# A change to a kernel

A Trainium2 kernel in raw Bass. Each change is traced through the code before it is run; then its result is given, and at the end why.

## The inputs

From the reference program:

~~~python
kernel_name = 'mk_pixart_resid_d1_seqx_r8_b65e8d'
~~~

The reference program's inputs, by name, type and shape:

~~~text
x: float32 [4, 512, 128]
ctx_1024: float32 [4, 77, 128]
condB_tau: float32 [4]
fside_BxS2_0: float32 [4, 77]
L0_xcond_Wq: float32 [128, 128]
L0_xcond_bq: float32 [128]
L0_xcond_Wk: float32 [128, 128]
L0_xcond_bk: float32 [128]
L0_xcond_Wv: float32 [128, 128]
L0_xcond_bv: float32 [128]
L0_xcond_Wo: float32 [128, 128]
L0_xcond_bo: float32 [128]
L0_ffn_expert_sel: float32 [64, 128]
L0_ffn_keys: float32 [64, 128, 128]
L0_ffn_values: float32 [64, 128, 128]
~~~

## The kernel

This version passes the check below. Parts that the changes do not touch are left out, as marked.

~~~python
from contextlib import ExitStack
import concourse.bass as bass
from concourse import mybir
F32 = mybir.dt.float32
BF16 = mybir.dt.bfloat16
F32R = mybir.dt.float32r
I32 = mybir.dt.int32
U32 = mybir.dt.uint32
ALU = mybir.AluOpType
ACT = mybir.ActivationFunctionType
AX = mybir.AxisListType
P = 128
B, L, D = 4, 512, 128
S = 77
H, E = 16, 8
HG = 4
NG = H // HG
R = HG * S
TR = R - 2 * P
RP = 2 * P + P // 2
UP = 5
NU = NG // 2 * UP
HR = HG * E
T = L // P
NT = B * T
NE, TOPK = 64, 4
GROUP = (2, 2)
FIRST = [sum(GROUP[:i]) for i in range(len(GROUP) + 1)]
TG = [T * g for g in GROUP]
CAP = [t * TOPK + NE for t in TG]
TILE0 = [sum(CAP[:i]) for i in range(len(GROUP) + 1)]
CH = 4
NCH = TILE0[-1] // CH
POOL = [i for i, g in enumerate(GROUP) for _ in range(g)]
UNIT = [n - FIRST[i] for n, i in enumerate(POOL)]
FULL = [TILE0[i] + ((u + 1) * T * P * TOPK - NE) // P + NE for i, u in zip(POOL, UNIT)]
UN = 4
VC = HG * E + HG
OC = 2 * VC
CNT = T * NE + NE
SCALE = 1.0 / float(E) ** 0.5
EPS = 1e-5
ZW = 4
def block_kernel(nc, x, ctx_in, tau, fside, Wq, bq, Wk, bk, Wv, bv, Wo, bo, esel, keys, values, out, xs, ys):
    xf = x.rearrange("b l d -> (b l) d")
    of = out.rearrange("b l d -> (b l) d")
    with ExitStack() as stack:
        def sb(name, shape, dt=F32):
            return stack.enter_context(nc.sbuf_tensor(name, shape, dt))
        def sem(name):
            return stack.enter_context(nc.semaphore(name))
# ... lines 52 to 106 left out
        PT = [sb(f"PT{k}", [P, NU, L]) for k in range(2)]
# ... lines 108 to 124 left out
        OH = sb("OH", [P, T, TOPK, NE], BF16)
# ... lines 126 to 166 left out
        early = [pt1[:, j * CH * P:(j + 1) * CH * P] for j in (NU - 2, NU - 1)]
        late = [xn1[:].rearrange("p t d -> p (t d)"), xnT[:]]
        prods = [[z.rearrange("p (t k e) -> p t k e", k=TOPK, e=NE) for z in (late if n == B - 1 else early)]
                 for n in range(B)]
        free = [pt0[:, t * TOPK * D:(t + 1) * TOPK * D] for t in range(8)]
# ... lines 172 to 179 left out
        psA = stack.enter_context(nc.psum_tensor("psA", [P, NG, 512], F32))
        psB = [stack.enter_context(nc.psum_tensor(f"psB{k}", [P, 512], F32)) for k in range(2)]
        psO = stack.enter_context(nc.psum_tensor("psO", [P, 512], F32))
        psM = stack.enter_context(nc.psum_tensor("psM", [P, 512], F32))
# ... lines 184 to 318 left out
        def at(m, d=0):
            return m[0] + (m[1] + d)
        def numbers(engine, m, chunks):
            _, vals = nc.values_load_multi_w_load_instructions(
                etab[0:1, bass.ds(at(m) * CH, chunks * CH)], engines=(engine,), min_val=0, max_val=NE - 1,
                skip_runtime_bounds_check_because="the table's values are capped where it is written")
            return [vals[c * CH:(c + 1) * CH] for c in range(chunks)]
        block = stack.enter_context(nc.Block())
        def load_rows(sp, m, k):
            sp.dma_start(xg[k], xs[bass.ds(at(m) * (CH * P), CH * P), :].rearrange("(p a) d -> p a d", p=P)
                         ).then_inc(xg_in[k], 16)
        def store_rows(sp, m, k):
            sp.wait_ge(g_y_sb, at(m, 1))
            sp.dma_start(ys[bass.ds(at(m) * (CH * P), CH * P), :].rearrange("(p a) d -> p a d", p=P),
                         yb[k].rearrange("p (a d) -> p a d", a=CH)).then_inc(y_out[k], 16)
        @block.sync
        def _(sp):
# ... lines 336 to 342 left out
            sp.dma_start(sel_nat, esel).then_inc(late_in, 16)
            with nc.allow_non_contiguous_dma(reason="broadcast rows, small"):
                sp.dma_start(bv_bc[:], bv.rearrange("(a d) -> a d", a=1).broadcast_to([P, D])).then_inc(late_in, 16)
                sp.dma_start(bo_bc[:], bo.rearrange("(a d) -> a d", a=1).broadcast_to([P, D])).then_inc(late_in, 16)
# ... lines 347 to 355 left out
            for g in range(len(GROUP)):
# ... lines 357 to 369 left out
                hi = TILE0[g + 1] // CH - UN
                with sp.Fori(lo // UN, hi // UN) as r:
                    for k in range(UN):
                        sp.wait_ge(g_xT_ps, r * UN + (k + 1))
                        load_rows(sp, (r * UN, k + UN), k)
                        store_rows(sp, (r * UN, k), k % 2)
            for k in range(UN):
                store_rows(sp, (0, NCH - UN + k), k % 2)
            with sp.Fori(0, NT // 2) as r:
                t0 = r * 2
                for k in range(2):
# ... lines 381 to 385 left out
        def _(pool):
# ... lines 387 to 441 left out
            def rstd1(n):
                if n:
                    pool.wait_ge(xn1_ready, n)
                rstd(n, nmean1, ve1, rs1, nm1, ve_done, ln1_rstd, nm1_done)
            def rstd2(n):
                if n:
                    pool.wait_ge(xn2_done, n)
                rstd(n, nmean2, ve2, rs2, nm2, ve2_done, ln2_rstd, nm2_done)
            def add_bo(n):
                pool.wait_ge(xn1_ready, n + 1)
                pool.wait_ge(late_in, 16 * 4)
                g.tensor_tensor(x_sb[:, n * T:(n + 1) * T, :], x_sb[:, n * T:(n + 1) * T, :],
                                bo_bc[:].rearrange("p d -> p () d").broadcast_to([P, T, D]), ALU.add
                                ).then_inc(xb_ready, 1)
            scatters = []
            def scatter(count):
                for _ in range(min(count, len(scatters))):
                    j = scatters.pop(0)
                    g.indirect_dma_start(out=xs[:, :], out_offset=bass.IndirectOffsetOnAxis(ap=slots[:, j:j + 1], axis=0),
                                         in_=xn2_sb[:, j // TOPK, :], in_offset=None).then_inc(scattered[j // (TG[0] * TOPK)], 16)
            def take_slots(n):
                pool.wait_ge(slots_done, n + 1)
                pool.wait_ge(xn2_done, n + 1)
                pool.wait_ge(zeroed[POOL[n]], 16 * CAP[POOL[n]] // ZW)
                scatters.extend(n * T * TOPK + j for j in range(T * TOPK))
            def spread_values(b):
                pool.wait_ge(vt_sb, b + 1)
                if b >= 2:
                    pool.wait_ge(o_ps, 2 * (b - 1))
                vb = Vb[b % 2]
                for p in range(NG // 2):
                    for a in range(2):
                        cols = slice((p + 2 * a) * HR, (p + 2 * a + 1) * HR)
                        v0, tail = UP * p + 2 * a, UP * p + UP - 1
                        g.tensor_tensor(vb[:, v0:v0 + 2, a * VC:a * VC + HR].rearrange("p c (h e) -> p c h e", h=HG),
                                        vt[:, b, 0:2, cols].rearrange("p c (h e) -> p c h e", h=HG),
                                        vmask[:, 0:2, :].rearrange("p c h -> p c h ()").broadcast_to([P, 2, HG, E]),
                                        ALU.mult)
                        ins = g.tensor_tensor(vb[:, tail:tail + 1, a * VC:a * VC + HR].rearrange("p c (h e) -> p c h e", h=HG),
                                              vt[:, b, 2:3, cols].rearrange("p c (h e) -> p c h e", h=HG),
                                              vmask[:, 2 + a:3 + a, :].rearrange("p c h -> p c h ()"
                                                                                 ).broadcast_to([P, 1, HG, E]), ALU.mult)
                ins.then_inc(vb_set, 1)
# ... lines 485 to 487 left out
                            base=0, channel_multiplier=1).then_inc(vm0_set, 1)
            g.affine_select(out=vm1[:], in_=onev[:, 0, :], pattern=[[-S, HG]], compare_op=ALU.is_ge, fill=0.0,
                            base=P + P // 2, channel_multiplier=1).then_inc(vm1_set, 1)
            pool.wait_ge(vm0_set, 1)
            g.affine_select(out=vmask[:, 0:3], in_=vm0[:], pattern=[[-P, 3], [S, HG]], compare_op=ALU.is_ge, fill=0.0,
                            base=S - 1, channel_multiplier=-1).then_inc(vmask_set, 1)
            pool.wait_ge(vm1_set, 1)
            g.affine_select(out=vm2[:], in_=vm1[:], pattern=[[S, HG]], compare_op=ALU.is_ge, fill=0.0,
                            base=S - 1 - P - P // 2, channel_multiplier=-1).then_inc(vm2_set, 1)
            pool.wait_ge(vm2_set, 1)
            g.affine_select(out=vmask[:, 3], in_=vm2[:], pattern=[[0, HG]], compare_op=ALU.is_ge, fill=0.0,
                            base=-(P // 2), channel_multiplier=1).then_inc(vmask_set, 1)
            pool.wait_ge(vmask_set, 2)
            for vb in Vb:
                for p in range(NG // 2):
                    for a in range(2):
                        v0, tail = UP * p + 2 * a, UP * p + UP - 1
                        c0 = a * VC + HR
                        g.tensor_copy(vb[:, v0:v0 + 2, c0:c0 + HG], vmask[:, 0:2, :]).then_inc(den_set, 1)
                        g.tensor_copy(vb[:, tail:tail + 1, c0:c0 + HG], vmask[:, 2 + a:3 + a, :]).then_inc(den_set, 1)
            spread_keys(0, 0)
            add_bo(0)
            spread_values(0)
            rstd1(1)
            spread_keys(1, 1)
            add_bo(1)
            spread_values(1)
            rstd1(2)
            spread_keys(2, 0)
            rstd2(0)
            add_bo(2)
            rstd1(3)
            spread_values(2)
            spread_keys(3, 1)
            rstd2(1)
            add_bo(3)
            spread_values(3)
            take_slots(0)
            scatter(11)
            rstd2(2)
            scatter(5)
            take_slots(1)
            scatter(13)
            rstd2(3)
            scatter(3)
            for n in range(2, B):
                take_slots(n)
                scatter(len(scatters))
            for j in range(NT * TOPK):
                n = j // (T * TOPK)
                grp = POOL[n]
                chunks = min(-(-FULL[n] // CH), TILE0[grp + 1] // CH)
                if j % (T * TOPK) == 0:
                    for k in range(2):
                        pool.wait_ge(y_out[k], 16 * ((chunks + 1 - k) // 2))
                g.indirect_dma_start(out=gb[j // TOPK][:, j % TOPK, :], out_offset=None, in_=ys[0:chunks * CH * P, :],
                                     in_offset=bass.IndirectOffsetOnAxis(ap=slots[:, j:j + 1], axis=0)
                                     ).then_inc(gb_in[j // TOPK], 16)
        @block.scalar
        def _(act):
            a = nc.scalar
            with nc.allow_non_contiguous_dma(reason="bias columns and broadcast rows, small"):
                for r in range(3):
                    act.dma_start(bkS[r * HR:(r + 1) * HR, :], bk.rearrange("(g p) -> p g", p=HR)).then_inc(b_in, 16)
                act.dma_start(tau_bc[:], tau.rearrange("(a d) -> a d", a=1).broadcast_to([P, B])).then_inc(b_in, 16)
                act.dma_start(delta_bc.rearrange("p (b s) -> p b s", b=B),
                              fside.rearrange("(a b) s -> a b s", a=1).broadcast_to([P, B, S])).then_inc(b_in, 16)
                act.dma_start(bq_col[:], bq.rearrange("(p a) -> p a", a=1)).then_inc(late_in, 16)
            def norm(n, src, dst, rs, nm, ready, done):
                act.wait_ge(ready, n + 1)
                for t in range(T):
                    ins = a.activation(dst[:, t, :], src[:, n * T + t, :], ACT.Identity, bias=nm[:, t:t + 1], scale=rs[:, t:t + 1])
                ins.then_inc(done, 1)
            def norm1(n):
                if n:
                    act.wait_ge(xnT_ps, n)
                norm(n, x_sb, xn1, rs1, nm1, nm1_done, xn1_ready)
            def norm2(n):
                norm(n, x1_sb, xn2_sb[:, n * T:(n + 1) * T], rs2, nm2, nm2_done, xn2_done)
            norm1(0)
            act.wait_ge(wT_ps, 1)
            a.copy(wT[:, 0], psB[0][:, 0:D]).then_inc(wT_sb, 1)
            a.copy(wT[:, 2:4].rearrange("p j d -> p (j d)"), psB[0][:, 2 * D:4 * D]).then_inc(wT_sb, 1)
# ... lines 571 to 586 left out
            def copy_shifts(n, k):
                act.wait_ge(mT_ps, n + 1)
                for gi in range(NG):
                    a.copy(qs[k][3 * HR:P, gi, :], mTp[gi * HR:(gi + 1) * HR, :]).then_inc(mT_sb, 1)
            def exps(n, k, v0, v1):
                for v in range(v0, v1):
                    act.wait_ge(b_ps, NU * n + v + 1)
                    a.activation(PT[0][:, v, :], psB[v % 2][:], ACT.Exp, scale=SCALE).then_inc(exp_done, 1)
# ... lines 595 to 599 left out
            def copy_xn2T(n):
                act.wait_ge(xn2T_ps, n + 1)
                a.copy(xn2T[:], turned[n][:, 0:L]).then_inc(xn2T_sb, 1)
# ... lines 603 to 616 left out
            for n in range(B):
                k = n % 2
                more = n + 1 < B
                if more:
                    copy_xnT(n + 1)
                copy_shifts(n, k)
                if n:
                    copy_aT(n - 1)
                if more:
                    copy_q(n + 1)
                exps(n, k, 0, 2)
                if more:
                    copy_stack(n + 1, 1 - k)
                exps(n, k, 2, 5)
# ... lines 631 to 645 left out
            def copy_gxT(m, k):
                act.wait_ge(g_xT_ps, at(m, 1))
                a.copy(xT[k], psA[:, k, :]).then_inc(g_xT_sb, 1)
            def stage_keys(m, k, es):
                for j in range(CH):
                    ins = a.copy(ke[k][:, j * P:(j + 1) * P], keys_sb[:, bass.ds(es[j], 1), :].rearrange("p a d -> p (a d)"))
                ins.then_inc(g_k_sb, 1)
# ... lines 653 to 658 left out
            for i in range(len(GROUP)):
                if i:
                    act.wait_ge(etab_done, i + 1)
                with act.Fori(TILE0[i] // (CH * UN) if i else 1, TILE0[i + 1] // (CH * UN)) as r:
                    es = numbers(mybir.EngineType.Activation, (r * UN, 0), UN)
                    for u in range(UN):
# ... lines 665 to 667 left out
        def _(dve):
# ... lines 669 to 700 left out
            def x_tile(n, t):
                return x_sb[:, bass.ds(n * T + t, 1), :].rearrange("p a d -> p (a d)")
            def x1_tile(n, t):
                return x1_sb[:, bass.ds(n * T + t, 1), :].rearrange("p a d -> p (a d)")
            def norm1_stats(n):
                dve.wait_ge(x_in if n else x0_in, 16)
                ln_stats(n, x_tile, st1, ln1_stats)
                if n:
                    dve.wait_ge(nm1_done, n)
                ln_aggr(n, st1, mv1, nmean1, ve1, ln1_stats, ln1_aggr, ve_done)
            def low_q(n):
                dve.wait_ge(qh_sb, n + 1)
                if n:
                    dve.wait_ge(stack_ps, NG * n)
                v.scalar_tensor_tensor(out=ql[:], in0=psA[:, 2, :], scalar=bq_col[:, 0:1], in1=qh[:].bitcast(F32),
                                       op0=ALU.add, op1=ALU.subtract).then_inc(ql_sb, 1)
            def maxima(n, k, u0, u1):
                for u in range(u0, u1):
                    t, p = u // 2, u % 2
                    dve.wait_ge(a_ps, 2 * T * n + u + 1)
                    v.tensor_reduce(mx[k][:, t, 8 * p:8 * p + 8].rearrange("p (a h) -> p a h", a=2),
                                    psA[:, 2 * p:2 * p + 2, 0:R].rearrange("p a (h s) -> p a h s", h=HG),
                                    AX.X, ALU.max).then_inc(max_done, 1)
            def split_max(n, k):
                dve.wait_ge(max_done, 2 * T * (n + 1))
                m = mx[k][:].rearrange("p t (g h) -> p (t g) h", g=NG)
                if n:
                    dve.wait_ge(mT_ps, n)
                v.tensor_scalar(negm[:, :, 0:HG], m, -1.0, None, ALU.mult).then_inc(split_hi, 1)
                dve.wait_ge(split_hi, n + 1)
                v.scalar_tensor_tensor(out=negm[:, :, HG:2 * HG], in0=m, scalar=-1.0, in1=negm[:, :, 0:HG],
                                       op0=ALU.mult, op1=ALU.subtract).then_inc(split_lo, 1)
            def normalise(n, p):
                dve.wait_ge(o_ps, 2 * n + p + 1)
                v.reciprocal(rd[p][:], ops[:, :, HR:VC]).then_inc(rden_done, 1)
                dve.wait_ge(rden_done, 2 * n + p + 1)
                v.tensor_tensor(a_sb[:, :, p, :].rearrange("p a (h e) -> p a h e", h=HG),
                                ops[:, :, 0:HR].rearrange("p a (h e) -> p a h e", h=HG),
                                rd[p][:].rearrange("p a h -> p a h ()").broadcast_to([P, 2 * T, HG, E]),
                                ALU.mult).then_inc(att_done, 1)
            def residual(n):
                dve.wait_ge(y_ps, n + 1)
                dve.wait_ge(xb_ready, n + 1)
                v.tensor_tensor(x1_sb[:, bass.ds(n * T, T), :], psM[:].rearrange("p (t d) -> p t d", t=T),
                                x_sb[:, bass.ds(n * T, T), :],
                                ALU.add).then_inc(x1_done, 1)
            def norm2_stats(n):
                dve.wait_ge(x1_done, n + 1)
                ln_stats(n, x1_tile, st2, ln2_stats)
                if n:
                    dve.wait_ge(nm2_done, n)
                ln_aggr(n, st2, mv2, nmean2, ve2, ln2_stats, ln2_aggr, ve2_done)
            def choose(n):
                dve.wait_ge(ex_done, n + 1)
                v.tensor_scalar(wv[:], ex[:], -1.0, -1.0, ALU.mult, ALU.add).then_inc(w_done, 1)
                dve.wait_ge(w_done, n + 1)
                for t in range(T):
                    ins = v.max(top[:, t, :], wv[:, t, :])
                ins.then_inc(top_done, 1)
                dve.wait_ge(top_done, n + 1)
                for t in range(T):
                    ins = v.max_index(tidx[:, t, :], top[:, t, :], wv[:, t, :])
                ins.then_inc(idx_done, 1)
                v.reciprocal(rgate[:], top[:, :, 0:TOPK]).then_inc(rgate_done, 1)
                dve.wait_ge(idx_done, n + 1)
                v.tensor_copy(tidf[:], tidx[:]).then_inc(tidf_done, 1)
                dve.wait_ge(tidf_done, n + 1)
                if n:
                    dve.wait_ge(prod_done, 2 * n)
                    dve.wait_ge(route_ps, n)
                v.tensor_tensor(OH[:], iota_e[:].rearrange("p e -> p () () e").broadcast_to([P, T, TOPK, NE]),
                                tidf[:, :, 0:TOPK].rearrange("p t k -> p t k ()").broadcast_to([P, T, TOPK, NE]),
                                ALU.is_equal).then_inc(oh_done, 1)
                dve.wait_ge(oh_done, 2 * n + 1)
                with nc.allow_low_precision(reason="sums of 0 and 1, at most 1: exact"):
                    v.tensor_tensor(OH2[:], OH[:, :, 0:2], OH[:, :, 2:4], ALU.add).then_inc(oh_done, 1)
                    dve.wait_ge(oh_done, 2 * n + 2)
                    v.tensor_tensor(mask[:], OH2[:, :, 0], OH2[:, :, 1], ALU.add).then_inc(mask_done, 1)
                dve.wait_ge(rgate_done, n + 1)
                v.tensor_scalar(gates[:, bass.ds(n * (T * TOPK), T * TOPK)], rgate[:].rearrange("p t k -> p (t k)"),
                                -1.0, None, ALU.mult).then_inc(gates_done, 1)
            def route_copy(n):
                dve.wait_ge(route_ps, n + 1)
                v.tensor_copy(rt[UNIT[n]][:], cnts[n][:, 0:CNT]).then_inc(rt_done, 1)
            def route_counts(n):
                i, u = POOL[n], UNIT[n]
                dve.wait_ge(rt_done, n + 1)
                total = rt[u][:, T * NE:CNT]
                if u:
                    v.tensor_tensor(cum[:], total, rt[u - 1][:, T * NE:CNT], ALU.add).then_inc(unit_done, 1)
                    dve.wait_ge(unit_done, 6 * i + 1)
                    total = cum[:]
                v.tensor_scalar(cnt_i[:], total, float(P - 1), None, ALU.add).then_inc(cnt_done, 1)
                dve.wait_ge(cnt_done, n + 1)
                v.tensor_scalar(cnt_t[:], cnt_i[:], 7, None, ALU.logical_shift_right).then_inc(shift_done, 1)
                dve.wait_ge(shift_done, n + 1)
                v.tensor_copy(ntile[u][:], cnt_t[:]).then_inc(ntile_done, 1)
                dve.wait_ge(ntile_done, n + 1)
                fresh, first = ntile[0], gbase[:, i:i + 1]
                if u:
                    v.tensor_tensor(newt[:], ntile[u][:], ntile[u - 1][:], ALU.subtract).then_inc(unit_done, 1)
                    v.scalar_tensor_tensor(out=thr[:], in0=ntile[u - 1][:], scalar=float(P), in1=rt[u - 1][:, T * NE:CNT],
                                           op0=ALU.mult, op1=ALU.subtract).then_inc(unit_done, 1)
                    v.tensor_tensor(start[:], sbase[u - 1][:], rt[u - 1][:, T * NE:CNT], ALU.add).then_inc(unit_done, 1)
                    dve.wait_ge(unit_done, 6 * i + 2)
                    fresh, first = newt, incl[u - 1][:, NE - 1:NE]
                v.tensor_tensor_scan(incl[u][:], fresh[:], zeros64[:], first, ALU.add, ALU.add).then_inc(incl_done, 1)
                dve.wait_ge(incl_done, n + 1)
                c = CAP[i]
                v.tensor_scalar(lecmp[0:c, :], incl[u][0:c, :], jcol[0:c, i:i + 1], 0.0, ALU.is_le, ALU.add,
                                accum_out=eju[0:c, n:n + 1]).then_inc(eju_done, 1)
                v.tensor_tensor(excl[:], incl[u][:], ntile[u][:], ALU.subtract).then_inc(excl_done, 1)
                dve.wait_ge(excl_done, n + 1)
                v.tensor_scalar(sbase[u][:], excl[:], float(P), None, ALU.mult).then_inc(base_done, 1)
                dve.wait_ge(base_done, n + 1)
                if u:
                    v.tensor_tensor(dbase[:], sbase[u][:], sbase[u - 1][:], ALU.subtract).then_inc(unit_done, 1)
                    dve.wait_ge(eju_done, n + 1)
                    v.tensor_scalar(ejw[0:c, i:i + 1], eju[0:c, n - 1:n], float(NE), -float(NE), ALU.is_ge, ALU.mult
                                    ).then_inc(unit_done, 1)
                    dve.wait_ge(unit_done, 6 * i + 6)
                    v.scalar_tensor_tensor(out=ej[0:c, i:i + 1], in0=ejw[0:c, i:i + 1], scalar=eju[0:c, n - 1:n],
                                           in1=eju[0:c, n:n + 1], op0=ALU.add, op1=ALU.add).then_inc(ej_done, 1)
            def route_places(n):
                i, u = POOL[n], UNIT[n]
                local = rt[u][:, 0:T * NE].rearrange("p (t e) -> p t e", e=NE)
                def each(z):
                    return z[:].rearrange("p e -> p () e").broadcast_to([P, T, NE])
                if n:
                    dve.wait_ge(prod_done, 2 * n)
                if not u:
                    v.tensor_tensor(pos[:], local, each(sbase[0]), ALU.add).then_inc(pos_done, 1)
                else:
                    dve.wait_ge(unit_done, 6 * i + 5)
                    v.tensor_tensor(far[:], local, each(thr), ALU.is_ge).then_inc(far_done, 1)
                    v.tensor_tensor(pos[:], local, each(start), ALU.add).then_inc(far_done, 1)
                    dve.wait_ge(far_done, 3 * i + 1)
                    v.tensor_tensor(far[:], far[:], each(dbase), ALU.mult).then_inc(far_done, 1)
                    dve.wait_ge(far_done, 3 * i + 3)
                    v.tensor_tensor(pos[:], pos[:], far[:], ALU.add).then_inc(pos_done, 1)
            def route_slots(n):
                prod = prods[n]
                dve.wait_ge(pos_done, n + 1)
                for h in range(2):
                    t0 = h * T // 2
                    if n:
                        dve.wait_ge(slotf_done, 2 * n - 1 + h)
                    v.tensor_tensor(prod[h], OH[:, t0:t0 + T // 2],
                                    pos[:, t0:t0 + T // 2].rearrange("p t e -> p t () e").broadcast_to([P, T // 2, TOPK, NE]),
                                    ALU.mult).then_inc(prod_done, 1)
                for h in range(2):
                    dve.wait_ge(prod_done, 2 * n + h + 1)
                    v.tensor_reduce(slotf[:, h * 8:h * 8 + 8], prod[h].rearrange("p t k e -> p (t k) e"),
                                    AX.X, ALU.add).then_inc(slotf_done, 1)
                j0 = n * T * TOPK
                dve.wait_ge(slotf_done, 2 * n + 2)
                if n:
                    dve.wait_ge(slots_done, n)
                v.tensor_copy(sloti[:], slotf[:]).then_inc(bits_done, 1)
                dve.wait_ge(bits_done, 5 * n + 1)
                v.tensor_scalar(srow[:], sloti[:], P - 1, 2, ALU.bitwise_and, ALU.logical_shift_left).then_inc(bits_done, 1)
                v.tensor_scalar(stile[:], sloti[:], 7, CH - 1, ALU.logical_shift_right, ALU.bitwise_and).then_inc(bits_done, 1)
                v.tensor_scalar(sloti[:], sloti[:], -CH * P, None, ALU.bitwise_and).then_inc(bits_done, 1)
                dve.wait_ge(bits_done, 5 * n + 3)
                v.tensor_tensor(srow[:], srow[:], stile[:], ALU.bitwise_or).then_inc(bits_done, 1)
                dve.wait_ge(bits_done, 5 * n + 5)
                v.tensor_tensor(slots[:, j0:j0 + T * TOPK], srow[:], sloti[:], ALU.bitwise_or).then_inc(slots_done, 1)
            def table(i):
                dve.wait_ge(ejT_ps, i + 1)
                v.tensor_scalar(etab[:, TILE0[i]:TILE0[i + 1]], tabs[i][:, 0:CAP[i]],
                                float(NE - 1), None, ALU.min).then_inc(etab_done, 1)
            norm1_stats(0)
            dve.wait_ge(wkT_ps, 1)
            v.tensor_copy(wkS, psB[1][:, 0:D].rearrange("p (g c) -> p g () c", g=NG).broadcast_to([P, NG, 3, HR])
                          ).then_inc(wkS_set, 1)
            dve.wait_ge(ctxT_ps, 1)
            v.tensor_copy(ctxT[:, :, 0:S], psM[:, 0:B * S].rearrange("p (b s) -> p b s", b=B)).then_inc(ctxT_sb, 1)
            v.tensor_copy(ctxT[:, :, S:R].rearrange("p b (h s) -> p b h s", h=HG - 1),
                          psM[:, 0:B * S].rearrange("p (b s) -> p b () s", b=B).broadcast_to([P, B, HG - 1, S])
                          ).then_inc(ctxT_sb, 1)
            dve.wait_ge(b_in, 16 * 5)
            v.tensor_copy(tau_rep.rearrange("p (b s) -> p b s", b=B),
                          tau_bc[:].rearrange("p b -> p b ()").broadcast_to([P, B, S])).then_inc(tau_set, 1)
            dve.wait_ge(tau_set, 1)
            for gi in range(NG):
                dve.wait_ge(kT_ps, gi + 1)
                v.scalar_tensor_tensor(out=KTf[0:3 * HR, gi, :], in0=psA[0:3 * HR, gi, 0:B * S], scalar=bkS[:, gi:gi + 1],
                                       in1=tau_rep[0:3 * HR], op0=ALU.add, op1=ALU.mult).then_inc(kTf_set, 1)
            lastb = slice(3 * HR, P)
            v.tensor_copy(dh[lastb], delta_bc[lastb]).then_inc(dh_set, 1)
            dve.wait_ge(dh_set, 1)
            v.tensor_tensor(dl[lastb], delta_bc[lastb], dh[lastb].bitcast(F32), ALU.subtract).then_inc(dl_set, 1)
            dve.wait_ge(dl_set, 1)
            dve.wait_ge(rm_set, 3)
            v.tensor_scalar(d3[lastb], dl[lastb], rm[lastb, 1:2], rm[lastb, 2:3], ALU.mult, ALU.add).then_inc(d3_set, 1)
            dve.wait_ge(d3_set, 1)
            for gi in range(NG):
                ins = v.scalar_tensor_tensor(out=K3[lastb, gi].rearrange("p b s -> p (b s)"), in0=dh[lastb].bitcast(F32),
                                             scalar=rm[lastb, 0:1], in1=d3[lastb], op0=ALU.mult, op1=ALU.add)
            ins.then_inc(delta_set, 1)
            lows = slice(HR, 2 * HR)
            dve.wait_ge(kTf_set, NG)
            for i, (b0, b1) in enumerate(((0, 1), (1, B))):
                dve.wait_ge(k3h_set, i + 1)
                k3 = K3[lows, :, b0:b1].rearrange("p g b s -> p g (b s)")
                v.tensor_tensor(k3, KTf[lows, :, b0 * S:b1 * S], k3.bitcast(F32), ALU.subtract).then_inc(k3_set, 1)
            dve.wait_ge(selT_ps, 1)
            v.tensor_copy(selT[:], psO[:, 0:NE]).then_inc(selT_sb, 1)
            low_q(0)
            def values(b):
                dve.wait_ge(v_ps, b + 1)
                v.tensor_tensor(vt[:, b], psB[b % 2][:, 0:3 * D].rearrange("p (c d) -> p c d", c=3),
                                bv_bc[:].rearrange("p d -> p () d").broadcast_to([P, 3, D]), ALU.add
                                ).then_inc(vt_sb, 1)
            dve.wait_ge(late_in, 16 * 4)
            norm1_stats(1)
            values(0)
            values(1)
            dve.wait_ge(negm_zeroed, 2)
            maxima(0, 0, 0, 2 * T)
            split_max(0, 0)
            values(2)
            values(3)
            for n in range(B):
                k = n % 2
                more = n + 1 < B
                if n:
                    normalise(n - 1, 1)
                if n + 2 < B:
                    norm1_stats(n + 2)
                if more:
                    low_q(n + 1)
                if n >= 2:
                    route_copy(n - 2)
                if n:
                    residual(n - 1)
                    norm2_stats(n - 1)
                if n >= 2:
                    route_counts(n - 2)
                    route_places(n - 2)
                    route_slots(n - 2)
                if n == B - 1:
                    table(0)
                if more:
                    maxima(n + 1, 1 - k, 0, 4)
                normalise(n, 0)
                if more:
                    maxima(n + 1, 1 - k, 4, 2 * T)
                    split_max(n + 1, 1 - k)
                if n:
                    choose(n - 1)
            normalise(B - 1, 1)
            route_copy(B - 2)
            route_counts(B - 2)
            route_places(B - 2)
            route_slots(B - 2)
            residual(B - 1)
            norm2_stats(B - 1)
            def relu_hidden(m, k):
                dve.wait_ge(g_h_ps, at(m, 1))
                v.tensor_scalar(hT[k], psB[k][:], 0.0, None, ALU.max).then_inc(g_h_sb, 1)
            def copy_out(m, k, stored):
                dve.wait_ge(g_y_ps, at(m, 1))
                if stored is not None:
                    dve.wait_ge(y_out[k], stored)
                v.tensor_copy(yb[k], (psO, psM)[k][:]).then_inc(g_y_sb, 1)
            choose(3)
            relu_hidden((0, 0), 0)
            relu_hidden((0, 1), 1)
            copy_out((0, 0), 0, None)
            route_copy(3)
            route_counts(3)
            relu_hidden((0, 2), 0)
            copy_out((0, 1), 1, None)
            route_places(3)
            relu_hidden((0, 3), 1)
            copy_out((0, 2), 0, 16)
            route_slots(3)
            relu_hidden((0, 4), 0)
            copy_out((0, 3), 1, 16)
            relu_hidden((0, 5), 1)
            copy_out((0, 4), 0, 32)
            table(1)
            relu_hidden((0, 6), 0)
            copy_out((0, 5), 1, 32)
            with dve.Fori(3, (NCH - 2) // 2) as r:
                for k in range(2):
                    relu_hidden((r * 2, k + 1), (1 + k) % 2)
                    copy_out((r * 2, k), k, r * 16)
            relu_hidden((0, NCH - 1), (NCH - 1) % 2)
            copy_out((0, NCH - 2), 0, (NCH - 2) * 8)
            copy_out((0, NCH - 1), 1, (NCH - 2) * 8)
            dve.wait_ge(gates_done, B)
            for t in range(NT):
                dve.wait_ge(gb_in[t], 16 * TOPK)
                if t >= 2:
                    dve.wait_ge(o_out[t % 2], 16 * (t // 2))
                for c in range(TOPK):
                    j = t * TOPK + c
                    if c:
                        dve.wait_ge(acc_done, j)
                    prev = ot[t % 2] if c else x1_sb[:, t, :]
                    v.scalar_tensor_tensor(out=ot[t % 2], in0=gb[t][:, c, :], scalar=gates[:, j:j + 1],
                                           in1=prev, op0=ALU.mult, op1=ALU.add).then_inc(acc_done, 1)
        @block.tensor
        def _(pe):
            t_ = nc.tensor
            pe.wait_ge(w_in, 16 * 5)
            pe.wait_ge(ident_set, 1)
            t_.transpose(psB[1][:, 0:D], w_nat[:, 1, :], ident[:]).then_inc(wkT_ps, 1)
            for b in range(B):
                ins = t_.transpose(psM[:, b * S:(b + 1) * S], ctx_nat[:, b, :], ident[0:S, 0:S])
            ins.then_inc(ctxT_ps, 1)
            for j in (0, 2, 3):
                ins = t_.transpose(psB[0][:, j * D:(j + 1) * D], w_nat[:, j, :], ident[:])
            ins.then_inc(wT_ps, 1)
            pe.wait_ge(wkS_set, 1)
            pe.wait_ge(ctxT_sb, 1)
            for gi in range(NG):
                t_.matmul(psA[0:3 * HR, gi, 0:B * S].rearrange("p (b s) -> p b s", b=B),
                          wkS[:, gi].rearrange("p r c -> p (r c)"), ctxT[:, :, 0:S], start=True, stop=True
                          ).then_inc(kT_ps, 1)
            def project_v(b):
                for c in range(2):
# ... lines 1025 to 1039 left out
            def project_q(n):
                pe.wait_ge(xnT_sb, n + 1)
                t_.matmul(psA[:, 2, :], wT[:, 0, :], xnT[:], start=True, stop=True).then_inc(q_ps, 1)
            def stack_q(n, k):
                pe.wait_ge(ql_sb, n + 1)
                for gi in range(NG):
                    t_.matmul(psA[:, gi, :], selq[:, gi, 0:4].rearrange("p r c -> p (r c)"), qh[:], start=True, stop=False)
                    t_.matmul(psA[:, gi, :], selq[:, gi, 2:6].rearrange("p r c -> p (r c)"), ql[:], start=False, stop=True
                              ).then_inc(stack_ps, 1)
# ... lines 1049 to 1068 left out
            def scores(n, k, v0, v1):
                for v in range(v0, v1):
                    p, j = v // UP, v % UP
                    g, c = p + 2 * (j // 2), j % 2
                    if j in (0, 2):
                        pe.wait_ge(mT_sb, NG * n + g + 1)
                    if n or v >= 2:
                        pe.wait_ge(exp_done, NU * n + v - 1)
                    if j < UP - 1:
                        t_.matmul(psB[v % 2][:], Ks[k][:, g, c * P:(c + 1) * P], qs[k][:, g, :], start=True, stop=True
                                  ).then_inc(b_ps, 1)
                    else:
                        t_.matmul(psB[v % 2][:], KsT[k][:, p, :], qs[k][:, p, :], start=True, stop=False)
                        t_.matmul(psB[v % 2][:], KsT[k][:, p + 2, :], qs[k][:, p + 2, :],
                                  start=False, stop=True).then_inc(b_ps, 1)
            def attend(n, v):
                p, j = v // UP, v % UP
                if v == 0:
                    pe.wait_ge(vb_set, n + 1)
                    if n:
                        pe.wait_ge(aT_sb, n)
                    if n == 2:
                        pe.wait_ge(rt_done, 1)
                if v == UP:
                    pe.wait_ge(att_done, 2 * n + 1)
                pe.wait_ge(exp_done, NU * n + v + 1)
                c0, c1 = ((j // 2) * VC, (j // 2 + 1) * VC) if j < UP - 1 else (0, OC)
                for t in range(T):
                    ins = t_.matmul(psO[:, t * OC + c0:t * OC + c1], PT[0][:, v, t * P:(t + 1) * P], Vb[n % 2][:, v, c0:c1],
                                    start=(j == 0 and t == 0), stop=(j == UP - 1 and t == T - 1))
                if j == UP - 1:
                    ins.then_inc(o_ps, 1)
            def turn_a(n):
                pe.wait_ge(att_done, 2 * n + 2)
                for t in range(T):
                    ins = t_.transpose(psO[:, t * P:(t + 1) * P], a_sb[:, 2 * t:2 * t + 2].rearrange("p a b c -> p (a b c)"), ident[:])
                ins.then_inc(aT_ps, 1)
            def project_out(n):
                pe.wait_ge(aT_sb, n + 1)
                if n + 1 < B:
                    pe.wait_ge(mT_sb, NG * (n + 2))
                if n:
                    pe.wait_ge(ex_done, n)
                for t in range(T):
                    ins = t_.matmul(psM[:, t * D:(t + 1) * D], aT[:, t * P:(t + 1) * P], wT[:, 3, :], start=True, stop=True)
                ins.then_inc(y_ps, 1)
            def turn_xn2(n):
                pe.wait_ge(xn2_done, n + 1)
                pe.wait_ge(x1_done, n + 1)
                transposes(xn2_sb[:, n * T:(n + 1) * T], turned[n], xn2T_ps)
            def logits(n):
                pe.wait_ge(xn2T_sb, n + 1)
                if n == B - 1:
                    pe.wait_ge(rt_done, n)
                for t in range(T):
                    ins = t_.matmul(lgs[n][:, t * NE:(t + 1) * NE], xn2T[:, t * P:(t + 1) * P], selT[:], start=True, stop=True)
                ins.then_inc(lg_ps, 1)
            def count(n):
                pe.wait_ge(mask_done, n + 1)
                if n == 0:
                    pe.wait_ge(aT_sb, 2)
                po = cnts[n][:, 0:T * NE].rearrange("p (t e) -> p t e", e=NE)
                t_.matmul(po, tri[:], mask[:], start=True, stop=False)
                for t in range(T - 1):
                    t_.matmul(po[:, t + 1:T, :], onesb[:], mask[:, t:t + 1, :].broadcast_to([P, T - 1 - t, NE]),
                              start=False, stop=(t == T - 2))
                for t in range(T):
                    ins = t_.matmul(cnts[n][:, T * NE:CNT], onesb[:], mask[:, t, :], start=(t == 0), stop=(t == T - 1))
                ins.then_inc(route_ps, 1)
            def turn_table(i):
                pe.wait_ge(ej_done, i + 1)
                if i:
                    pe.wait_ge(ex_done, B)
                t_.matmul(tabs[i][:, 0:CAP[i]], ej[0:CAP[i], i:i + 1], ident[0:CAP[i], 0:CAP[i]],
                          start=True, stop=True).then_inc(ejT_ps, 1)
            pe.wait_ge(late_in, 16 * 4)
            t_.transpose(psO[:, 0:NE], sel_nat, ident[0:NE, 0:NE]).then_inc(selT_ps, 1)
            pe.wait_ge(kTf_set, NG)
            turn_xn1(0)
            pe.wait_ge(wT_sb, 2)
            project_q(0)
            pe.wait_ge(ctxT_zeroed, 1)
            pe.wait_ge(ctxT_sb, 2)
            for b in range(2):
                project_v(b)
            pe.wait_ge(selq_set, 2)
            stack_q(0, 0)
            for u in range(2 * T):
                scores_for_max(0, 0, u)
            for b in range(2, B):
                pe.wait_ge(vt_sb, b - 1)
                project_v(b)
            pe.wait_ge(identb_set, 1)
            pe.wait_ge(vt_sb, B)
            pe.wait_ge(kb_zeroed, 2)
            pe.wait_ge(selT_sb, 1)
            pe.wait_ge(tri_set, 1)
            pe.wait_ge(den_set, 4 * NG)
            for n in range(B):
                k = n % 2
                more = n + 1 < B
                shift_rows(n)
                if more:
                    turn_xn1(n + 1)
                if n:
                    turn_a(n - 1)
                if more:
                    project_q(n + 1)
                if n >= 2:
                    count(n - 2)
                scores(n, k, 0, 2)
                if n:
                    project_out(n - 1)
                if more:
                    stack_q(n + 1, 1 - k)
                scores(n, k, 2, 3)
                attend(n, 0)
                for u in range(2 * T):
                    if more:
                        scores_for_max(n + 1, 1 - k, u)
                    if 3 + u < NU:
                        scores(n, k, 3 + u, 4 + u)
                    if u < 4:
                        attend(n, 1 + u)
                    elif u > 4:
                        attend(n, u)
                    if n and u == 3:
                        turn_xn2(n - 1)
                    if n and u == 5:
                        logits(n - 1)
                    if n == B - 1 and u == 4:
                        turn_table(0)
                attend(n, 8)
                attend(n, 9)
            turn_a(B - 1)
            count(B - 2)
            project_out(B - 1)
            turn_xn2(B - 1)
            logits(B - 1)
            def turn_rows(m, k, arrived):
                pe.wait_ge(xg_in[k], arrived)
                if not isinstance(m[0], int) or m[1] >= 2:
                    pe.wait_ge(g_xT_sb, at(m, -1))
                for j in range(CH):
                    ins = t_.transpose(psA[:, k % 2, j * P:(j + 1) * P], xg[k][:, j, :], ident[:])
                ins.then_inc(g_xT_ps, 1)
            def times_keys(m, k):
                pe.wait_ge(g_xT_sb, at(m, 1))
                pe.wait_ge(g_k_sb, at(m, 1))
                if not isinstance(m[0], int) or m[1] >= 2:
                    pe.wait_ge(g_h_sb, at(m, -1))
                for j in range(CH):
                    ins = t_.matmul(psB[k][:, j * P:(j + 1) * P], ke[k][:, j * P:(j + 1) * P],
                                    xT[k][:, j * P:(j + 1) * P], start=True, stop=True)
                ins.then_inc(g_h_ps, 1)
            def times_values(m, k, es):
                pe.wait_ge(g_h_sb, at(m, 1))
                if not isinstance(m[0], int) or m[1] >= 2:
                    pe.wait_ge(g_y_sb, at(m, -1))
                for j in range(CH):
                    ins = t_.matmul((psO, psM)[k][:, j * D:(j + 1) * D], hT[k][:, j * P:(j + 1) * P],
                                    vals_sb[:, bass.ds(es[j], 1), :].rearrange("p a d -> p (a d)"), start=True, stop=True)
                ins.then_inc(g_y_ps, 1)
            pe.wait_ge(etab_done, 1)
            pe.wait_ge(rt_done, 2)
            pe.wait_ge(k_in, 16)
            pe.wait_ge(v_in, 16)
            turn_rows((0, 0), 0, 16)
            turn_rows((0, 1), 1, 16)
            es = numbers(mybir.EngineType.PE, (0, 0), UN)
            times_keys((0, 0), 0)
            def step(m, arrived, es_before):
                base, off = m
                turn_rows((base, off + 1), (off + 1) % UN, arrived)
                times_keys(m, off % 2)
                times_values((base, off - 1), (off - 1) % 2, es_before)
            for m in range(1, UN):
                step((0, m), 16 * ((m + 1) // UN + 1), es[m - 1])
                if m == 1:
                    count(B - 1)
            es = numbers(mybir.EngineType.PE, (0, UN - 1), UN + 1)
            for m in range(UN, 2 * UN):
                step((0, m), 16 * ((m + 1) // UN + 1), es[m - UN])
                if m == UN:
                    turn_table(1)
            with pe.Fori(2, NCH // UN - 1) as r:
                es = numbers(mybir.EngineType.PE, (r * UN, -1), UN + 1)
                for u in range(UN):
                    step((r * UN, u), r * 16 + 16 * ((u + 1) // UN + 1), es[u])
            es = numbers(mybir.EngineType.PE, (0, NCH - UN - 1), UN + 1)
            for m in range(NCH - UN, NCH - 1):
                step((0, m), 16 * ((m + 1) // UN + 1), es[m % UN])
            m = (0, NCH - 1)
            times_keys(m, (NCH - 1) % 2)
            times_values((0, NCH - 2), (NCH - 2) % 2, es[UN - 1])
            times_values(m, (NCH - 1) % 2, es[UN])
_INS = ["x", "ctx_1024", "condB_tau", "fside_BxS2_0", "L0_xcond_Wq", "L0_xcond_bq", "L0_xcond_Wk", "L0_xcond_bk",
        "L0_xcond_Wv", "L0_xcond_bv", "L0_xcond_Wo", "L0_xcond_bo", "L0_ffn_expert_sel", "L0_ffn_keys", "L0_ffn_values"]
def kernel(**inputs):
    import numpy as _np
    import concourse.bacc as _bacc
    from concourse import mybir as _mybir
    from concourse.bass_utils import run_bass_kernel_spmd as _run
    nc = _bacc.Bacc("TRN2", target_bir_lowering=False, num_devices=1)
    arrays, args = {}, []
    for name in _INS:
        a = _np.ascontiguousarray(inputs[name])
        arrays[f"in_{name}_dram"] = a
        args.append(nc.dram_tensor(f"in_{name}_dram", a.shape, _mybir.dt.from_np(a.dtype), kind="ExternalInput").ap())
    args.append(nc.dram_tensor("out_0_dram", (B, L, D), F32, kind="ExternalOutput").ap())
    for name in ("sorted_rows", "result_rows"):
        args.append(nc.dram_tensor(name, (TILE0[-1] * P, D), F32, kind="Internal").ap())
    block_kernel(nc, *args)
    r = _run(nc, [arrays], core_ids=[0])
    return r.results[0]["out_0_dram"]
~~~

## The check

Each version is built for the chip and then run in the instruction-level simulator with its race detector on. The run must end, and the outputs must be finite and agree with the reference within bounds. A version can fail by a data race, a semaphore race, a deadlock, NaN or inf, wrong values, a read of memory that it has not written, or a refusal by the build. The simulator fills memory that was never written with NaN and refuses most reads of bytes that still belong to an earlier tile.

## Change 1, to the kernel above

~~~diff
--- before.py
+++ after.py
@@ -523,13 +523,13 @@
             add_bo(3)
             spread_values(3)
             take_slots(0)
-            scatter(11)
+            scatter(9)
             rstd2(2)
-            scatter(5)
+            scatter(7)
             take_slots(1)
-            scatter(13)
+            scatter(6)
             rstd2(3)
-            scatter(3)
+            scatter(10)
             for n in range(2, B):
                 take_slots(n)
                 scatter(len(scatters))
@@ -795,6 +795,8 @@
                 v.tensor_scalar(cnt_t[:], cnt_i[:], 7, None, ALU.logical_shift_right).then_inc(shift_done, 1)
                 dve.wait_ge(shift_done, n + 1)
                 v.tensor_copy(ntile[u][:], cnt_t[:]).then_inc(ntile_done, 1)
+            def route_tiles(n):
+                i, u = POOL[n], UNIT[n]
                 dve.wait_ge(ntile_done, n + 1)
                 fresh, first = ntile[0], gbase[:, i:i + 1]
                 if u:
@@ -838,7 +840,7 @@
                     v.tensor_tensor(far[:], far[:], each(dbase), ALU.mult).then_inc(far_done, 1)
                     dve.wait_ge(far_done, 3 * i + 3)
                     v.tensor_tensor(pos[:], pos[:], far[:], ALU.add).then_inc(pos_done, 1)
-            def route_slots(n):
+            def route_products(n):
                 prod = prods[n]
                 dve.wait_ge(pos_done, n + 1)
                 for h in range(2):
@@ -848,10 +850,13 @@
                     v.tensor_tensor(prod[h], OH[:, t0:t0 + T // 2],
                                     pos[:, t0:t0 + T // 2].rearrange("p t e -> p t () e").broadcast_to([P, T // 2, TOPK, NE]),
                                     ALU.mult).then_inc(prod_done, 1)
+            def route_sums(n):
+                prod = prods[n]
                 for h in range(2):
                     dve.wait_ge(prod_done, 2 * n + h + 1)
                     v.tensor_reduce(slotf[:, h * 8:h * 8 + 8], prod[h].rearrange("p t k e -> p (t k) e"),
                                     AX.X, ALU.add).then_inc(slotf_done, 1)
+            def route_slots(n):
                 j0 = n * T * TOPK
                 dve.wait_ge(slotf_done, 2 * n + 2)
                 if n:
@@ -865,6 +870,13 @@
                 v.tensor_tensor(srow[:], srow[:], stile[:], ALU.bitwise_or).then_inc(bits_done, 1)
                 dve.wait_ge(bits_done, 5 * n + 5)
                 v.tensor_tensor(slots[:, j0:j0 + T * TOPK], srow[:], sloti[:], ALU.bitwise_or).then_inc(slots_done, 1)
+            def route(n):
+                route_counts(n)
+                route_tiles(n)
+                route_places(n)
+                route_products(n)
+                route_sums(n)
+                route_slots(n)
             def table(i):
                 dve.wait_ge(ejT_ps, i + 1)
                 v.tensor_scalar(etab[:, TILE0[i]:TILE0[i + 1]], tabs[i][:, 0:CAP[i]],
@@ -924,38 +936,56 @@
             for n in range(B):
                 k = n % 2
                 more = n + 1 < B
+                late = n >= 2
                 if n:
                     normalise(n - 1, 1)
                 if n + 2 < B:
                     norm1_stats(n + 2)
+                if late:
+                    choose(n - 2)
                 if more:
                     low_q(n + 1)
-                if n >= 2:
+                if late:
                     route_copy(n - 2)
                 if n:
                     residual(n - 1)
                     norm2_stats(n - 1)
-                if n >= 2:
-                    route_counts(n - 2)
-                    route_places(n - 2)
-                    route_slots(n - 2)
-                if n == B - 1:
+                if late and not more:
+                    route(n - 2)
                     table(0)
                 if more:
-                    maxima(n + 1, 1 - k, 0, 4)
+                    maxima(n + 1, 1 - k, 0, 2)
+                    if late:
+                        route_counts(n - 2)
+                    maxima(n + 1, 1 - k, 2, 3)
+                    if late:
+                        route_tiles(n - 2)
+                    maxima(n + 1, 1 - k, 3, 4)
+                    if late:
+                        route_places(n - 2)
                 normalise(n, 0)
                 if more:
-                    maxima(n + 1, 1 - k, 4, 2 * T)
+                    maxima(n + 1, 1 - k, 4, 5)
+                    if late:
+                        route_products(n - 2)
+                    maxima(n + 1, 1 - k, 5, 6)
+                    if late:
+                        route_sums(n - 2)
+                    maxima(n + 1, 1 - k, 6, 7)
+                    if late:
+                        route_slots(n - 2)
+                    maxima(n + 1, 1 - k, 7, 2 * T)
                     split_max(n + 1, 1 - k)
-                if n:
-                    choose(n - 1)
             normalise(B - 1, 1)
-            route_copy(B - 2)
-            route_counts(B - 2)
-            route_places(B - 2)
-            route_slots(B - 2)
+            choose(B - 2)
             residual(B - 1)
             norm2_stats(B - 1)
+            route_copy(B - 2)
+            route(B - 2)
+            choose(B - 1)
+            route_copy(B - 1)
+            route(B - 1)
+            table(1)
             def relu_hidden(m, k):
                 dve.wait_ge(g_h_ps, at(m, 1))
                 v.tensor_scalar(hT[k], psB[k][:], 0.0, None, ALU.max).then_inc(g_h_sb, 1)
@@ -964,26 +994,12 @@
                 if stored is not None:
                     dve.wait_ge(y_out[k], stored)
                 v.tensor_copy(yb[k], (psO, psM)[k][:]).then_inc(g_y_sb, 1)
-            choose(3)
             relu_hidden((0, 0), 0)
             relu_hidden((0, 1), 1)
             copy_out((0, 0), 0, None)
-            route_copy(3)
-            route_counts(3)
             relu_hidden((0, 2), 0)
             copy_out((0, 1), 1, None)
-            route_places(3)
-            relu_hidden((0, 3), 1)
-            copy_out((0, 2), 0, 16)
-            route_slots(3)
-            relu_hidden((0, 4), 0)
-            copy_out((0, 3), 1, 16)
-            relu_hidden((0, 5), 1)
-            copy_out((0, 4), 0, 32)
-            table(1)
-            relu_hidden((0, 6), 0)
-            copy_out((0, 5), 1, 32)
-            with dve.Fori(3, (NCH - 2) // 2) as r:
+            with dve.Fori(1, (NCH - 2) // 2) as r:
                 for k in range(2):
                     relu_hidden((r * 2, k + 1), (1 + k) % 2)
                     copy_out((r * 2, k), k, r * 16)
@@ -1174,11 +1190,13 @@
                     turn_a(n - 1)
                 if more:
                     project_q(n + 1)
-                if n >= 2:
+                if n >= 2 and more:
                     count(n - 2)
                 scores(n, k, 0, 2)
                 if n:
                     project_out(n - 1)
+                if n >= 2 and not more:
+                    count(n - 2)
                 if more:
                     stack_q(n + 1, 1 - k)
                 scores(n, k, 2, 3)
@@ -1196,15 +1214,17 @@
                         turn_xn2(n - 1)
                     if n and u == 5:
                         logits(n - 1)
-                    if n == B - 1 and u == 4:
-                        turn_table(0)
                 attend(n, 8)
                 attend(n, 9)
+                if n == B - 1:
+                    turn_table(0)
             turn_a(B - 1)
+            project_out(B - 1)
             count(B - 2)
-            project_out(B - 1)
             turn_xn2(B - 1)
             logits(B - 1)
+            count(B - 1)
+            turn_table(1)
             def turn_rows(m, k, arrived):
                 pe.wait_ge(xg_in[k], arrived)
                 if not isinstance(m[0], int) or m[1] >= 2:
@@ -1244,13 +1264,9 @@
                 times_values((base, off - 1), (off - 1) % 2, es_before)
             for m in range(1, UN):
                 step((0, m), 16 * ((m + 1) // UN + 1), es[m - 1])
-                if m == 1:
-                    count(B - 1)
             es = numbers(mybir.EngineType.PE, (0, UN - 1), UN + 1)
             for m in range(UN, 2 * UN):
                 step((0, m), 16 * ((m + 1) // UN + 1), es[m - UN])
-                if m == UN:
-                    turn_table(1)
             with pe.Fori(2, NCH // UN - 1) as r:
                 es = numbers(mybir.EngineType.PE, (r * UN, -1), UN + 1)
                 for u in range(UN):
~~~

### Trace

1. The hunks in order.
 - Pool queue: the scatter counts 11/5/13/3 become 9/7/6/10. This touches `scatters`, `slots` and `scattered`.
 - DVE: `route_counts` is cut after `ntile_done`, and the rest becomes `route_tiles`.
 - DVE: `route_slots` is cut into `route_products`, `route_sums` and `route_slots`. A new `route(n)` chains the six parts.
 - DVE loop: `choose(n - 1)` at the end of trip n becomes `choose(n - 2)` near the start. The route parts go between `maxima` pieces on trip 2. On trip 3 there is `route(n - 2)` followed by `table(0)`.
 - DVE tail: `choose(2)`, `route(2)`, `choose(3)`, `route(3)` and `table(1)` all precede the expert loop. The Fori start goes from 3 to 1.
 - PE loop: on trip 3 `count(1)` goes after `project_out(2)`. `turn_table(0)` moves from `u == 4` to after `attend(n, 9)`.
 - PE tail: `project_out(3)` goes before `count(2)`. `count(3)` and `turn_table(1)` go before the expert loop and leave the step loops.

2. Scatter counts. `take_slots(0)` adds T*TOPK = 16 entries, and 9+7 = 16. `take_slots(1)` adds 16, and 6+10 = 16. Each list is empty before the next `take_slots`, and the index `j // (TG[0] * TOPK)` still gets the same j values. Every column of `slots` used lies under a `slots_done` wait, so the totals agree.

3. Names after the cuts. `route_tiles` uses `i, u`, which it sets itself, and `rt`, `ntile`, `sbase`, which are outer buffers. It opens with `dve.wait_ge(ntile_done, n + 1)`. `total` is used only in the first part. `route_sums` redefines `prod` and waits `prod_done, 2 * n + h + 1`. `route_slots` defines `j0` and waits `slotf_done, 2 * n + 2`. No name is left undefined.

4. `choose` shifted by one trip: are its reuse waits met? On trip 2, `choose(0)` waits only `ex_done` 1 and its own chain. On trip 3, `choose(1)` waits `prod_done, 2` and `route_ps, 1`. The two increments come from `route_products(0)` on trip 2 between `maxima` pieces, and the count from `count(0)` on PE trip 2. Both precede it. In the tail, `choose(2)` waits `prod_done` 4, given by `route(1)`, and `choose(3)` waits 6, given by `route(2)`. The internal order holds. The body of `exp_logits` and its place in the ACT loop are left out, so `ex_done` is taken as it is.

5. PE trip 2 against DVE trip 2. PE runs `project_q(3)`, then `count(0)` with `pe.wait_ge(mask_done, 1)`. DVE runs `normalise(1, 1)`, `choose(0)`, `low_q(3)`, `route_copy(0)`. `normalise(1, 1)` waits `o_ps` 4, from `attend(1, 9)`, which PE finished on trip 1. `choose(0)` gives `mask_done` 1, `count(0)` gives `route_ps` 1, and `route_copy(0)` gives `rt_done` 1, which `attend(2, 0)` waits for. No ring appears among these.

 Then `maxima(3, ...)` alternates with the route parts. `route_places(0)` precedes `normalise(2, 0)`, and the chain for n=0 needs only `rt_done` 1 from outside, so `attend(2, 5)` with `att_done` 5 is reached.

6. PE trip 3, moved `count(1)`. It waits `mask_done` 2 from `choose(1)`, which DVE runs right after `normalise(2, 1)`. `project_out(2)` ahead of it waits `aT_sb` 3 and `ex_done` 2. `turn_a(2)` waits `att_done` 6, which is `normalise(2, 1)`. DVE then runs `route_copy(1)` (needs `route_ps` 2), `residual(2)` (needs `y_ps` 3) and `norm2_stats(2)`. Both needed increments come on PE before `scores(3, 1, 2, 3)`, so DVE gets to `route(1)`. The bank of `cnts[1]` is defined in left-out lines, so no collision claim is made either way.

7. `route(1)` on trip 3. i=0, u=1. `unit_done` has its six increments: 1 in `route_counts`, 3 more in `route_tiles` before the scan, then `dbase` and `ejw`. The waits 1, 2, 6 and 5 are reachable in program order. The wait at 2 covers `newt`, and the later waits at 6 and 5 cover the others. `ej_done` becomes 1. `route_slots(1)` waits `slots_done, 1`, given on trip 2. So `route(1)` ends.

8. `table(0)` on trip 3, the next DVE instruction: `dve.wait_ge(ejT_ps, i + 1)`, so `ejT_ps` ≥ 1. The question is which PE instruction raises it, and when. The only increment is in `turn_table`: `.then_inc(ejT_ps, 1)`. The first call is now under `if n == B - 1:` after `attend(n, 8)` and `attend(n, 9)`.

9. What PE must pass on trip 3 before that call. The u loop with n=3, `more` false:
 - u=0..3: `scores(3, 1, 3 + u, 4 + u)` and `attend(3, 1 + u)`, so v=1..4.
 - u=4: `scores(3, 1, 7, 8)`, no attend. The old `turn_table(0)` stood here.
 - u=5: `scores(3, 1, 8, 9)`, then `attend(3, 5)`.

 In `attend`, v=5 equals UP, so `pe.wait_ge(att_done, 2 * n + 1)` asks for 7.

10. Who gives `att_done` 7? `normalise` increments it once per call. The calls in order are (0,0), (0,1), (1,0), (1,1), (2,0), (2,1), (3,0), so the seventh is `normalise(3, 0)`. On DVE trip 3 the order is `normalise(2, 1)`, `choose(1)`, `route_copy(1)`, `residual(2)`, `norm2_stats(2)`, `route(1)`, `table(0)`, and only then `normalise(n, 0)`. At the moment `table(0)` waits, `att_done` is 6.

 The ring is: DVE in `table(0)` waits for `ejT_ps` 1; PE gives it in `turn_table(0)` after `attend(3, 9)`; PE stops in `attend(3, 5)` on `att_done` 7; DVE gives that in `normalise(3, 0)`, behind `table(0)`.

11. Can any reordering break the ring? A wait standing on a queue holds what follows it on that engine. The Trainium skill's page on the tensor engine says that PE only pulls LDWEIGHTS ahead and that matmuls start and complete in program order, and that the vector engine is strict FIFO. `turn_table(0)` is a matmul behind the blocked one, and `normalise(3, 0)` is behind `table(0)`. No printed line of ACT, Pool or SP increments `ejT_ps` or `att_done`. The left-out helpers `scores_for_max`, `shift_rows`, `turn_xn1` and `transposes` are not called with those semaphores in the printed calls. In the earlier text the call at u=4 stood before `attend(3, 5)`, so that version was free of this ring.

12. Remaining places. In the DVE tail, `relu_hidden` and `copy_out` for m=0..1 are unrolled and the Fori starts at r=1. It runs `relu_hidden(3)` with `copy_out(2)` waiting `r * 16` = 16 on `y_out[0]`, as the unrolled form did. PE `logits(3)` waits `rt_done` 3. It comes after `count(2)`, and DVE's `route_copy(2)` follows `norm2_stats(3)`, which needs `project_out(3)`, now issued first. `turn_table(1)` waits `ej_done` 2 from `route(3)`, after `count(3)`. These agree, but execution does not reach them.

13. Weighing. The ring in step 10 depends on no timing: with the printed order it closes on every schedule, on the last trip of the attention loop. PSUM sharing for `cnts` and `tabs` cannot be judged from the printed lines, and nothing printed shows a race before the ring. The forecast is that DVE stands in `table(0)` and PE in `attend(3, 5)` for ever, and the run ends as a deadlock.

Verdict before the run: it deadlocks (chance of passing: 2 in 100).

### Result

The version deadlocked.

~~~text
DeadlockException: Deadlock detected!
simulate(): machine quiescent with 19 timeline(s) still parked — deadlock:
  core 0 I-114: parked on SemWait { wait: SyncWait { sync_type: semaphore, id: 109, ant_name: Some("scattered0"), wait_mode: sem_ge_imm, wait_value: Some(512), wait_reg: None }, receive_overhead_ns: 0 }
  core 0 I-1167: parked on SemWait { wait: SyncWait { sync_type: semaphore, id: 191, ant_name: Some("lg_ps"), wait_mode: sem_ge_imm, wait_value: Some(3), wait_reg: None }, receive_overhead_ns: 4 }
  core 0 I-2117: parked on SemWait { wait: SyncWait { sync_type: semaphore, id: 220, ant_name: Some("ejT_ps"), wait_mode: sem_ge_imm, wait_value: Some(1), wait_reg: None }, receive_overhead_ns: 7 }
[cut]
~~~

## Trying a fix

Step 10 found this ring: I-2117, parked on `ejT_ps` at 1, is `table(0)`, and `lg_ps` at 3 awaits `logits(2)`, behind the blocked `attend(3, 5)`. The cut message omits `att_done`. `turn_table(0)` must precede `attend(3, 5)`; `u == 4` restores its earlier PSUM order.

~~~diff
--- before.py
+++ after.py
@@ -1215,8 +1215,8 @@
                     if n and u == 5:
                         logits(n - 1)
+                    if n == B - 1 and u == 4:
+                        turn_table(0)
                 attend(n, 8)
                 attend(n, 9)
-                if n == B - 1:
-                    turn_table(0)
             turn_a(B - 1)
             project_out(B - 1)
~~~

At `u == 4` PE waits only for `ej_done` 1, which `route(1)` gives once `route_ps` 2 and `y_ps` 3 are in; `table(0)` then frees `normalise(3, 0)`. The risk lies in the tail, hidden until now: `route(2)` writes `early` in `pt1` after `norm2_stats(3)`, so left-out expert buffers on those bytes may race with it. That weighs almost as much as a pass. Chance of passing: 57 in 100.

The patched version passed the check.

The pass confirms the cure and showed no race in the tail; the patched version was not run on a chip. The forecast's risk rested on left-out lines. "`turn_table(0)` must precede `attend(3, 5)`" is false: with `turn_table(0)` left late, `table(0)` behind `normalise(3, 0)` would also open the ring. "At `u == 4` PE waits only for `ej_done` 1" holds for the call of `turn_table(0)` alone: `scores(3, 1, 7, 8)` just ahead of it also waits for `mT_sb` 16 and `exp_done` 36. The patch gives up the change's later place for `turn_table(0)`, but no other move.

## Why change 1 failed

The rule, from the code, is that a wait holds everything behind it on its queue. Before the change `table(0)` also stood ahead of `normalise(3, 0)`, but `turn_table(0)` stood ahead of `attend(3, 5)`, so nothing that it needed lay behind `table(0)`. A chip would hang too (not run): the Trainium skill's page on debugging hangs names unsatisfiable semaphore waits as a cause.

The trace in hindsight. The forecast was right, and steps 8 to 10 decided it; their counts hold when recounted. The `prod_done` waits 2, 4 and 6 of step 4 and the six `unit_done` increments of step 7 recount as stated. Step 6 left out one wait of `project_out(2)`, `mT_sb` 16, and step 12 left out that `relu_hidden` for m=2 is unrolled too; neither bears on the ring.

The pass of the patched version, which keeps the other moves, also settles for the simulator step 12's unreached tail and the open PSUM doubt about `cnts`. For `tabs` it does so with `turn_table(0)` at its earlier place and `turn_table(1)` at its new one. `exp_logits` in step 4 and the helpers named in step 11 rested on left-out lines.

To carry over. When a producer moves later on one engine's queue, list the waits it now stands behind, and check whether any of them is met, directly or through further engines, only by work queued behind the consumer's wait on the other engine.
